# A change to a kernel

A Trainium2 kernel in Tile for eight cores. Each change is traced through the code before it is run; then its result is given, and at the end why.

## The inputs

From the reference program:

~~~python
kernel_name = 'mk_xattn_ffn_d1_seqx_r4_cf50e4'
~~~

The reference program's inputs, by name, type and shape, before any split over the cores:

~~~text
x: bfloat16 [2, 1024, 256]
ctx_1024: bfloat16 [2, 77, 256]
mask_1xSxS2_ff0: bfloat16 [1, 1024, 77]
L0_xattn_kernel_q: bfloat16 [256, 256]
L0_xattn_bias_q: bfloat16 [256]
L0_xattn_kernel_k: bfloat16 [256, 256]
L0_xattn_bias_k: bfloat16 [256]
L0_xattn_kernel_v: bfloat16 [256, 256]
L0_xattn_bias_v: bfloat16 [256]
L0_ffn_gate_w: bfloat16 [256, 32]
L0_ffn_shared_gate_w: bfloat16 [256, 512]
L0_ffn_shared_up_w: bfloat16 [256, 512]
L0_ffn_shared_down_w: bfloat16 [512, 256]
L0_ffn_routed_gate_w: bfloat16 [32, 256, 512]
L0_ffn_routed_up_w: bfloat16 [32, 256, 512]
L0_ffn_routed_down_w: bfloat16 [32, 512, 256]
~~~

## The kernel

This version passes the check below.

~~~python
import contextlib
import concourse.bass as bass
import concourse.tile as tile
from concourse import mybir
BF = mybir.dt.bfloat16
F16 = mybir.dt.float16
F32 = mybir.dt.float32
MD = mybir.dt.float32r
I32 = mybir.dt.int32
U32 = mybir.dt.uint32
ALU = mybir.AluOpType
ACT = mybir.ActivationFunctionType
AX = mybir.AxisListType
DRAM = bass.MemoryType.DRAM
PSUM = bass.MemoryType.PSUM
EIGHT = ("core_a", "core_b", "hbm")
FOUR = ("core_b", "hbm")
GROUP = [list(range(8))]
NR = 5
NX = NR + 3
M64 = 1.5 * 2.0 ** 29
M128 = 1.5 * 2.0 ** 30
NKEY = 77
NK = 78
def input_shard_spec():
    return {
        "x": ("core_a", FOUR, None),
        "ctx_1024": ("core_a", None, None),
        "mask_1xSxS2_ff0": (None, FOUR, None),
    }
def kernel(tc, ins, outs):
    nc = tc.nc
    V, S, G, PE, SP = nc.vector, nc.scalar, nc.gpsimd, nc.tensor, nc.sync
    out = outs[0]
    pidv = nc.vector.partition_id()
    with (
        tc.tile_pool(name="cst", bufs=1) as cst,
        tc.tile_pool(name="wk", bufs=1) as wk,
        tc.tile_pool(name="rot", bufs=2) as rot,
        tc.tile_pool(name="dram", bufs=1, space=DRAM) as dp,
        tc.tile_pool(name="ps", bufs=2, space=PSUM) as ps,
        tc.manual_schedule(),
    ):
        def load(eng, shape, src, name, pool=cst):
            t = pool.tile(shape, BF, name=name)
            eng.dma_start(out=t[:], in_=src)
            return t
        wq = load(SP, [128, 2, 256], ins["L0_xattn_kernel_q"][:].rearrange("(k p) d -> p k d", p=128), "wq")
        ctx = load(SP, [NKEY, 256], ins["ctx_1024"][0], "ctx")
        wkk = load(SP, [128, 2, 256], ins["L0_xattn_kernel_k"][:].rearrange("(k p) d -> p k d", p=128), "wkk")
        x = load(SP, [128, 2, 256], ins["x"][0].rearrange("(t p) f -> p t f", p=128), "x")
        wv = load(SP, [128, 2, 256], ins["L0_xattn_kernel_v"][:].rearrange("(k p) d -> p k d", p=128), "wv")
        bvr = load(SP, [1, 256], ins["L0_xattn_bias_v"][:].unsqueeze(0), "bvr")
        mask = load(SP, [128, 2, NKEY], ins["mask_1xSxS2_ff0"][0].rearrange("(t p) f -> p t f", p=128), "mask")
        gw = load(SP, [128, 2, 32], ins["L0_ffn_gate_w"][:].rearrange("(k p) e -> p k e", p=128), "gw")
        sg = load(SP, [128, 2, 512], ins["L0_ffn_shared_gate_w"][:].rearrange("(k p) i -> p k i", p=128), "sg")
        su = load(SP, [128, 2, 512], ins["L0_ffn_shared_up_w"][:].rearrange("(k p) i -> p k i", p=128), "su")
        sd = load(SP, [128, 4, 256], ins["L0_ffn_shared_down_w"][:].rearrange("(k p) i -> p k i", p=128), "sd")
        rg = cst.tile([128, NR, 2, 512], BF, name="rg")
        ru = cst.tile([128, NR, 2, 512], BF, name="ru")
        rd = cst.tile([128, NR, 4, 256], BF, name="rd")
        pids = nc.sync.partition_id()
        def routed_load(r, names="gud", expert=None):
            e = pids * 4 + r if expert is None else expert
            for n in names:
                dst, src, k = {"g": (rg, "L0_ffn_routed_gate_w", 2), "u": (ru, "L0_ffn_routed_up_w", 2),
                               "d": (rd, "L0_ffn_routed_down_w", 4)}[n]
                SP.dma_start(out=dst[:, r], in_=ins[src][bass.ds(e, 1)].rearrange("o (k p) i -> p (o k) i", p=128))
        routed_load(0)
        routed_load(1)
        tinyo = wk.tile([128, 2], F32, name="tinyo")
        tiny = wk.tile([128, 2], F32, name="tiny")
        V.memset(tiny[:], 0.0)
        S.activation(tinyo[:], tiny[:], ACT.Exp)
        onesb = cst.tile([128, 128], BF, name="onesb")
        V.memset(onesb[:], 1.0)
        V.tensor_copy(tiny[:, 0:1], onesb[:, bass.ds(pidv, 1)])
        ident = cst.tile([128, 128], BF, name="ident")
        G.affine_select(out=ident[:], in_=onesb[:], compare_op=ALU.is_equal, fill=0.0, base=0,
                        pattern=[[-1, 128]], channel_multiplier=1)
        bkc = load(G, [128, 2], ins["L0_xattn_bias_k"][:].rearrange("(k p) -> p k", p=128), "bkc")
        bq = load(G, [128, 2], ins["L0_xattn_bias_q"][:].rearrange("(k p) -> p k", p=128), "bq")
        bvc = load(G, [128, 2], ins["L0_xattn_bias_v"][:].rearrange("(k p) -> p k", p=128), "bvc")
        negc = cst.tile([128, 2], BF, name="negc")
        V.memset(negc[:], -1.0 / 256.0)
        mhalf = cst.tile([128, 2], F32, name="mhalf")
        V.memset(mhalf[:], -0.5)
        ctxT = wk.tile([128, 2, NK], BF, name="ctxT")
        V.memset(ctxT[:, :, NKEY:NK], 0.0)
        p = wk.tile([128, 2, NK], MD, name="p")
        V.memset(p[:].bitcast(F32)[:, :, NKEY:NK], 0.0)
        identf = cst.tile([128, 128], MD, name="identf")
        V.tensor_copy(identf[:], ident[:])
        PARTS = ((0, 6), (6, 12), (12, 16))
        A1x = [wk.tile([128, 128, b - a], BF, name=f"A1x{a}") for a, b in PARTS]
        for A, (a, b) in zip(A1x[:2], PARTS):
            S.activation(A[:, 64:128], onesb[:, 0:64].unsqueeze(2).to_broadcast([128, 64, b - a]), ACT.Copy, scale=0.0)
        V.memset(A1x[2][:, 64:128], 0.0)
        ipi = cst.tile([128, 128], I32, name="ipi")
        G.iota(ipi[:], pattern=[[1, 128]], base=0, channel_multiplier=0)
        zerob = cst.tile([128, 128], BF, name="zerob")
        G.memset(zerob[:], 0.0)
        ntri = cst.tile([128, 128], BF, name="ntri")
        G.affine_select(out=ntri[:], in_=zerob[:], compare_op=ALU.is_gt, fill=-1.0, base=0,
                        pattern=[[1, 128]], channel_multiplier=-1)
        none = cst.tile([128, 128], BF, name="none")
        G.memset(none[:], -1.0)
        bkf = wk.tile([128, 2], F32, name="bkf")
        G.tensor_scalar(bkf[:], bkc[:], 1.0 / 16.0, None, op0=ALU.mult)
        tki = cst.tile([128, 16], I32, name="tki")
        G.iota(tki[:], pattern=[[128, 8], [1024, 2]], base=0, channel_multiplier=1)
        x8i = cst.tile([128, 8], I32, name="x8i")
        G.iota(x8i[:], pattern=[[32, 4], [8, 2]], base=0, channel_multiplier=0)
        m8 = cst.tile([128, 32, 8], F32, name="m8")
        iof = cst.tile([128, 32], F32, name="iof")
        tkf = cst.tile([128, 16], F32, name="tkf")
        iop = cst.tile([128, 128, 8], BF, name="iop")
        t1i = cst.tile([128, 8, 4], I32, name="t1i")
        id4 = wk.tile([128, 4], F32, name="id4")
        xall = dp.tile([2048, 256], BF, name="xall")
        mall = wk.tile([128, 8, 36], F16, name="mall")
        sall = wk.tile([128, 8, 2], F32, name="sall")
        dall = dp.tile([4 * 1024 + 4 * 512, 256], BF, name="dall")
        fall = [wk.tile([128, 8, 256], BF, name=f"fall{t}") for t in range(2)]
        cc = tc.collective(replica_groups=GROUP, sems=6 + NX, shared_outs=[
            xall[:], mall[:], sall[:], dall[:], fall[0][:], fall[1][:]]).__enter__()
        sems = list(cc.sems)
        def bcast(dst, src, pattern, acquire):
            sem = sems.pop()
            inc = cc.remote_dma_broadcast_einops(dst, src, remote_sem=sem, repeat=pattern)
            cc.wait_inc(sem, inc, acquire=[acquire])
        def small(shape, dtype=F32, name="sm", tag="sm"):
            return ps.tile(shape, dtype, name=name, tag=tag)
        def fill(dst, n):
            for _ in range(n):
                PE.matmul(dst, lhsT=onesb[:, :dst.shape[0]], rhs=onesb[:, :dst.shape[-1]], start=True, stop=True)
        wps = small([128, 128], F32, "wps", tag="d")
        fill(wps[:], 18)
        wmp = small([128, 2], F32, "wmp", tag="g")
        for j in range(2):
            for k in range(2):
                PE.matmul(wmp[:, j:j + 1], lhsT=wq[:, k, j * 128:(j + 1) * 128], rhs=negc[:, 0:1],
                          start=k == 0, stop=k == 1)
        ctp = small([128, 2, 80], BF, "ctp")
        for k in range(2):
            PE.transpose(ctp[:, k, :NKEY], ctx[:, k * 128:(k + 1) * 128], ident[:NKEY, :NKEY])
        wqps = [small([128, 256], BF, "wqp", tag="ud"[j]) for j in range(2)]
        for j in range(2):
            for k in range(2):
                PE.transpose(wqps[j][:, k * 128:(k + 1) * 128], wq[:, k, j * 128:(j + 1) * 128], ident[:])
        wmn = wk.tile([128, 2], F32, name="wmn")
        wqT = wk.tile([128, 2, 256], MD, name="wqT")
        V.tensor_copy(wmn[:], wmp[:])
        S.copy(ctxT[:, :, :NKEY], ctp[:, :, :NKEY])
        S.activation(wqT[:, 0, :], wqps[0][:], ACT.Identity, bias=wmn[:, 0:1])
        V.tensor_scalar(wqT[:, 1, :], wqps[1][:], wmn[:, 1:2], None, op0=ALU.add)
        kpps = [small([128, NK], F32, "kpp", tag="gu"[j]) for j in range(2)]
        fill(kpps[0][:], 1)
        for j in range(2):
            for k in range(2):
                PE.matmul(kpps[j][:], lhsT=wkk[:, k, j * 128:(j + 1) * 128], rhs=ctxT[:, k, :],
                          start=k == 0, stop=k == 1)
        xp = small([128, 2, 256], BF, "xp")
        Ap = small([128, 2, NK], F32, "Ap", tag="d")
        fill(Ap[:].rearrange("p a b -> p (a b)")[:, 0:128], 3)
        for k in range(2):
            for t in range(2):
                PE.transpose(xp[:, k, t * 128:(t + 1) * 128], x[:, t, k * 128:(k + 1) * 128], ident[:])
        fill(Ap[:].rearrange("p a b -> p (a b)")[:, 0:128], 1)
        st1 = wk.tile([128, 2, 6], F32, name="st1")
        mv1 = wk.tile([128, 2, 2], F32, name="mv1")
        xT = wk.tile([128, 2, 256], BF, name="xT")
        kpT = [wk.tile([128, NK], MD, name=f"kpT{j}") for j in range(2)]
        S.activation(kpT[0][:], kpps[0][:], ACT.Identity, bias=bkf[:, 0:1], scale=1.0 / 16.0)
        V.tensor_scalar(kpT[1][:], kpps[1][:], 1.0 / 16.0, bkf[:, 1:2], op0=ALU.mult, op1=ALU.add)
        V.bn_stats(st1[:, 0, :], x[:, 0, :])
        V.bn_stats(st1[:, 1, :], x[:, 1, :])
        S.copy(xT[:], xp[:])
        for t in range(2):
            V.bn_aggr(mv1[:, t, :], st1[:, t, :])
        ve1 = wk.tile([128, 2], F32, name="ve1")
        V.tensor_scalar(ve1[:], mv1[:, :, 1], 1e-5, None, op0=ALU.add)
        bqb = wk.tile([128, 2, 128], MD, name="bqb")
        G.tensor_copy(bqb[:], bq[:].unsqueeze(2).to_broadcast([128, 2, 128]))
        bvf = wk.tile([128, 2], F32, name="bvf")
        G.tensor_copy(bvf[:], bvc[:])
        rstd1 = wk.tile([128, 2], F32, name="rstd1")
        G.tensor_tensor(rstd1[:], ve1[:], mhalf[:], op=ALU.pow)
        xc = wk.tile([128, 2, 256], F32, name="xc")
        for t in range(2):
            G.tensor_scalar(xc[:, t, :], x[:, t, :], mv1[:, t, 0:1], None, op0=ALU.subtract)
        G.tensor_scalar(iop[:], ipi[:].unsqueeze(2).to_broadcast([128, 128, 8]), -63.5, None, op0=ALU.add)
        G.memset(m8[:], 1.0)
        G.memset(m8[:, :, 0:1], 0.0)
        G.iota(t1i[:], pattern=[[128, 8], [1024, 4]], base=64, channel_multiplier=0)
        for k in range(2):
            for j in range(2):
                PE.matmul(Ap[:, k, :], lhsT=wqT[:, j, k * 128:(k + 1) * 128], rhs=kpT[j][:],
                          start=j == 0, stop=j == 1)
        gsp = small([128, 32], F32, "gsp", tag="d")
        for k in range(2):
            PE.matmul(gsp[:], lhsT=onesb[:], rhs=gw[:, k, :], start=k == 0, stop=k == 1)
        S.copy(iof[:], ipi[:, 0:32])
        S.copy(tkf[:], tki[:])
        gc = wk.tile([128, 2, 32], MD, name="gc")
        gch = wk.tile([128, 2, 2, 32], BF, name="gch")
        for k in range(2):
            V.scalar_tensor_tensor(gc[:, k, :], in0=gsp[:], scalar=-1.0 / 256.0, in1=gw[:, k, :],
                                   op0=ALU.mult, op1=ALU.add)
        ccp = small([128, NK], F32, "ccp", tag="g")
        for j in range(2):
            PE.matmul(ccp[:], lhsT=bqb[:, j, :], rhs=kpT[j][:], start=j == 0, stop=j == 1)
        Ah = wk.tile([128, 2, NK], BF, name="Ah")
        Al = wk.tile([128, 2, NK], BF, name="Al")
        S.copy(Ah[:], Ap[:])
        V.tensor_tensor(Al[:], Ap[:], Ah[:], op=ALU.subtract)
        cm = wk.tile([128, 2, NKEY], F32, name="cm")
        V.tensor_tensor(cm[:], mask[:], ccp[:, :NKEY].unsqueeze(1).to_broadcast([128, 2, NKEY]), op=ALU.add)
        vtp = small([128, 2, NK], F32, "vtp", tag="u")
        for j in range(2):
            for k in range(2):
                PE.matmul(vtp[:, j, :], lhsT=wv[:, k, j * 128:(j + 1) * 128], rhs=ctxT[:, k, :],
                          start=k == 0, stop=k == 1)
        vpT = wk.tile([128, 2, NK], MD, name="vpT")
        for j in range(2):
            S.activation(vpT[:, j, :], vtp[:, j, :], ACT.Identity, bias=bvf[:, j:j + 1])
        lgps = [small([128, NK], F32, "lgp") for t in range(2)]
        vpp = small([NK, 256], F32, "vpp", tag="g")
        fill(vpp[:, 0:128], 6)
        for t in range(2):
            for n, part in enumerate((Ah, Al)):
                for k in range(2):
                    PE.matmul(lgps[t][:], lhsT=xT[:, k, t * 128:(t + 1) * 128], rhs=part[:, k, :],
                              start=n == 0 and k == 0, stop=n == 1 and k == 1)
        for k in range(2):
            PE.matmul(vpp[:], lhsT=ctxT[:, k, :], rhs=wv[:, k, :], start=k == 0, stop=False)
        PE.matmul(vpp[:], lhsT=onesb[:1, :NK], rhs=bvr[:], start=False, stop=True)
        ptps = [small([NK, 128], F32, "ptp", tag="du"[t]) for t in range(2)]
        fill(ptps[0][:], 4)
        vgp = small([NK, 32], F32, "vgp", tag="g")
        for k in range(2):
            PE.matmul(vgp[:], lhsT=vpT[:, k, :], rhs=gc[:, k, :], start=k == 0, stop=k == 1)
        vgx = wk.tile([NK, 32], MD, name="vgx")
        psm = wk.tile([128, 2], F32, name="psm")
        lg = wk.tile([128, 2, NKEY], F32, name="lg")
        nmx = wk.tile([128, 2], F32, name="nmx")
        rsm = wk.tile([128, 2], F32, name="rsm")
        pT = wk.tile([NK, 2, 128], MD, name="pT")
        def logits(t):
            V.scalar_tensor_tensor(lg[:, t, :], in0=lgps[t][:, :NKEY], scalar=rstd1[:, t:t + 1], in1=cm[:, t, :],
                                   op0=ALU.mult, op1=ALU.add)
            if t == 0:
                V.tensor_copy(gch[:, 0], gc[:].bitcast(F32))
            else:
                V.tensor_tensor(gch[:, 1], gc[:].bitcast(F32), gch[:, 0], op=ALU.subtract)
            V.tensor_reduce(nmx[:, t:t + 1], lg[:, t, :], axis=AX.X, op=ALU.max, negate=True)
        def expo(t):
            S.activation(p[:, t, :NKEY], lg[:, t, :], ACT.Exp, bias=nmx[:, t:t + 1], scale=1.0,
                         accum_out=psm[:, t:t + 1])
        logits(0)
        logits(1)
        fill(ptps[0][:], 4)
        xgp = small([128, 2, 32], F32, "xgp", tag="sm")
        for t in range(2):
            for n in range(2):
                for k in range(2):
                    PE.matmul(xgp[:, t, :], lhsT=xT[:, k, t * 128:(t + 1) * 128], rhs=gch[:, n, k, :],
                              start=n == 0 and k == 0, stop=n == 1 and k == 1)
        xg = wk.tile([128, 2, 32], F32, name="xg")
        expo(0)
        S.copy(vgx[:], vgp[:])
        expo(1)
        S.copy(xg[:], xgp[:])
        vst = wk.tile([NK, 6], F32, name="vst")
        vmv = wk.tile([NK, 2], F32, name="vmv")
        vpx = wk.tile([NK, 258], MD, name="vpx")
        nvm = wk.tile([NK, 1], F32, name="nvm")
        V.bn_stats(vst[:], vpp[:])
        PE.matmul(ptps[0][:], lhsT=p[:, 0, :], rhs=identf[:], start=True, stop=True)
        PE.matmul(ptps[1][:], lhsT=p[:, 1, :], rhs=identf[:], start=True, stop=True)
        V.tensor_copy(pT[:, 0, :], ptps[0][:])
        V.reciprocal(rsm[:, 0:1], psm[:, 0:1])
        V.bn_aggr(vmv[:], vst[:])
        V.tensor_copy(pT[:, 1, :], ptps[1][:])
        V.tensor_scalar(nvm[:], vmv[:, 0:1], -1.0, None, op0=ALU.mult)
        V.reciprocal(rsm[:, 1:2], psm[:, 1:2])
        rtps = [small([128, 32], F32, "rtp", tag=("u", "sm")[t]) for t in range(2)]
        rl = wk.tile([128, 2, 32], F32, name="rl")
        mx8 = wk.tile([128, 2, 8], F32, name="mx8")
        ix8 = wk.tile([128, 2, 8], U32, name="ix8")
        def router(t):
            V.scalar_tensor_tensor(rl[:, t, :], in0=rtps[t][:], scalar=rsm[:, t:t + 1], in1=xg[:, t, :],
                                   op0=ALU.mult, op1=ALU.add)
        for t in range(2):
            PE.matmul(rtps[t][:], lhsT=pT[:, t, :], rhs=vgx[:], start=True, stop=True)
        router(0)
        S.activation(vpx[:, 0:256], vpp[:], ACT.Identity, bias=nvm[:, 0:1])
        V.tensor_copy(vpx[:, 256:258], vmv[:, 0:1].to_broadcast([NK, 2]))
        V.max(mx8[:, 0, :], rl[:, 0, :])
        router(1)
        V.max_index(ix8[:, 0, :], mx8[:, 0, :], rl[:, 0, :])
        V.max(mx8[:, 1, :], rl[:, 1, :])
        V.max_index(ix8[:, 1, :], mx8[:, 1, :], rl[:, 1, :])
        meta = wk.tile([128, 36], F16, name="meta")
        oh = wk.tile([128, 2, 32], BF, name="oh")
        V.tensor_tensor(oh[:], ix8[:, :, 0].unsqueeze(2).to_broadcast([128, 2, 32]),
                        iof[:].unsqueeze(1).to_broadcast([128, 2, 32]), op=ALU.is_equal)
        V.tensor_copy(meta[:, 0:2], ix8[:, :, 0])
        V.tensor_copy(id4[:], iof[:, bass.ds(pidv * 4, 4)])
        xb = cst.tile([128, 8], F32, name="xb")
        V.tensor_scalar(xb[:], x8i[:], id4[:, 0:1], 16.0, op0=ALU.add, op1=ALU.mult)
        ops_ = []
        fps3 = small([128, 128], F32, "fps3", tag="u")
        fill(fps3[:], 8)
        for t in range(2):
            op_ = small([128, 258], F32, "op_", tag="gd"[t])
            ops_.append(op_)
            PE.matmul(op_[:], lhsT=pT[:, t, :], rhs=vpx[:], start=True, stop=True)
        fill(fps3[:], 6)
        lrp = small([128, 3, 32], F32, "lrp", tag="u")
        PE.matmul(lrp[:, 0, :], lhsT=ntri[:], rhs=oh[:, 0, :], start=True, stop=False)
        PE.matmul(lrp[:, 0, :], lhsT=none[:], rhs=oh[:, 1, :], start=False, stop=True)
        PE.matmul(lrp[:, 1, :], lhsT=ntri[:], rhs=oh[:, 1, :], start=True, stop=True)
        PE.matmul(lrp[:, 2, :], lhsT=onesb[:], rhs=oh[:, 0, :], start=True, stop=False)
        PE.matmul(lrp[:, 2, :], lhsT=onesb[:], rhs=oh[:, 1, :], start=False, stop=True)
        fps = small([128, 128], F32, "fps")
        fill(fps[:], 56)
        x2 = wk.tile([128, 2, 256], F32, name="x2")
        x2b = wk.tile([128, 2, 256], BF, name="x2b")
        sq = wk.tile([128, 2, 256], BF, name="sq")
        vs2 = wk.tile([128, 2], F32, name="vs2")
        m2 = wk.tile([128, 2], F32, name="m2")
        def res2(t):
            V.scalar_tensor_tensor(x2[:, t, :], in0=ops_[t][:, 0:256], scalar=rsm[:, t:t + 1], in1=xc[:, t, :],
                                   op0=ALU.mult, op1=ALU.add)
            S.copy(x2b[:, t, :], x2[:, t, :])
        S.copy(meta[:, 4:36], lrp[:, 2, :])
        res2(0)
        lrj = wk.tile([128, 2, 32], F32, name="lrj")
        V.scalar_tensor_tensor(lrj[:], in0=lrp[:, 0:2, :], scalar=-63.5, in1=oh[:], op0=ALU.add, op1=ALU.mult)
        with nc.allow_low_precision(reason="one term is not zero, a multiple of 1/2 below 1024"):
            V.tensor_reduce(meta[:, 2:4], lrj[:], axis=AX.X, op=ALU.add)
        bcast(mall[:], meta[:], "R p f -> S p R f", mall[:])
        xv = xall[:].rearrange("(t c p) f -> t p c f", t=2, p=128)
        bcast(xv[0], x2b[:, 0:1, :], "R p a f -> S p (R a) f", xv[0])
        res2(1)
        bcast(xv[1], x2b[:, 1:2, :], "R p a f -> S p (R a) f", xv[1])
        G.memset(rg[0:1, 2, 0, 0:1], 0.0)
        routed_load(2, "g")
        for t in range(2):
            V.scalar_tensor_tensor(m2[:, t:t + 1], in0=ops_[t][:, 256:257], scalar=rsm[:, t:t + 1],
                                   in1=mv1[:, t, 0:1], op0=ALU.mult, op1=ALU.add)
        r5 = wk.tile([128, 8, 2, 5], F32, name="r5")
        S.activation(sq[:, 0, :], x2[:, 0, :], ACT.Square, accum_out=vs2[:, 0:1])
        S.copy(r5[:, :, :, 4], mall[:, :, 2:4])
        S.activation(sq[:, 1, :], x2[:, 1, :], ACT.Square, accum_out=vs2[:, 1:2])
        c32 = wk.tile([128, 32, 8], F32, name="c32")
        S.copy(c32[:], mall[:, :, 4:36].rearrange("p c e -> p e c"))
        ve2 = wk.tile([128, 2], F32, name="ve2")
        G.tensor_scalar(ve2[:], vs2[:], 1.0 / 256.0, 1e-5, op0=ALU.mult, op1=ALU.add)
        rstd2 = wk.tile([128, 2], F32, name="rstd2")
        G.tensor_tensor(rstd2[:], ve2[:], mhalf[:], op=ALU.pow)
        zz = wk.tile([128, 2], F32, name="zz")
        G.tensor_tensor(zz[:], mx8[:, :, 0], rstd2[:], op=ALU.mult)
        th = wk.tile([128, 2], F32, name="th")
        S.activation(th[:], zz[:], ACT.Tanh, scale=0.5)
        hb = [wk.tile([128, 256], BF, name=f"hb{t}") for t in range(2)]
        S.activation(hb[0][:], x2[:, 0, :], ACT.Copy, scale=rstd2[:, 0:1])
        sc = wk.tile([128, 2], F32, name="sc")
        G.tensor_scalar(sc[:], th[:], 1.0, 0.5, op0=ALU.add, op1=ALU.mult)
        G.tensor_tensor(sc[:], sc[:], rstd2[:], op=ALU.mult)
        G.memset(ru[0:1, 2, 0, 0:1], 0.0)
        routed_load(2, "u")
        bcast(sall[:], sc[:], "R p f -> S p R f", sall[:])
        G.memset(rg[0:1, 3, 0, 0:1], 0.0)
        routed_load(3, "g")
        S.activation(tinyo[:], hb[0][:, 0:2], ACT.Silu)
        cn4 = wk.tile([128, 4, 8], F32, name="cn4")
        oh4 = wk.tile([128, 8, 2, 4], F32, name="oh4")
        inc4 = wk.tile([128, 4, 8], F32, name="inc4")
        oh4f = oh4[:].rearrange("p c t e -> p (c t) e")
        w0 = wk.tile([128, 16, 4], F32, name="w0")
        rk = wk.tile([128, 16], F32, name="rk")
        b128 = wk.tile([128, 16], F32, name="b128")
        pos = wk.tile([128, 16], BF, name="pos")
        R0 = wk.tile([128, 16, 4], F16, name="R0")
        M = wk.tile([128, 16, 4], F32, name="M")
        Rs = wk.tile([128, 16, 4], F16, name="Rs")
        b4 = b128[:].unsqueeze(2).to_broadcast([128, 16, 4])
        V.tensor_copy(cn4[:], mall[:, :, bass.ds(pidv * 4 + 4, 4)].rearrange("p c e -> p e c"))
        V.tensor_tensor(oh4[:], mall[:, :, 0:2].unsqueeze(3).to_broadcast([128, 8, 2, 4]),
                        id4[:].unsqueeze(1).unsqueeze(1).to_broadcast([128, 8, 2, 4]), op=ALU.is_equal)
        V.tensor_tensor_scan(inc4[:].rearrange("p e c -> p (e c)"), m8[:, 0:4, :].rearrange("p e c -> p (e c)"),
                             cn4[:].rearrange("p e c -> p (e c)"), 0.0, op0=ALU.mult, op1=ALU.add)
        V.tensor_tensor(w0[:], oh4f, tkf[:].unsqueeze(2).to_broadcast([128, 16, 4]), op=ALU.mult)
        V.tensor_tensor(r5[:, :, :, 0:4], inc4[:].rearrange("p e c -> p c e").unsqueeze(2).to_broadcast([128, 8, 2, 4]),
                        oh4[:], op=ALU.mult)
        V.tensor_reduce(rk[:], r5[:].rearrange("p c t e -> p (c t) e"), axis=AX.X, op=ALU.add)
        V.tensor_scalar(b128[:], rk[:], M128, M128, op0=ALU.add, op1=ALU.subtract)
        V.tensor_tensor(pos[:], rk[:], b128[:], op=ALU.subtract)
        V.scalar_tensor_tensor(R0[:], in0=b4, scalar=0.0, in1=w0[:], op0=ALU.is_equal, op1=ALU.mult)
        def a1_part(A, pos_, n, w=128):
            a, b = PARTS[n]
            V.tensor_tensor(A[n][:, 0:w], iop[:, 0:w, 0:b - a], pos_[:, a:b].unsqueeze(1).to_broadcast([128, w, b - a]),
                            op=ALU.is_equal)
        def bycol(dst, A, R):
            for (a, b), An in zip(PARTS, A):
                for c in range(a, b):
                    PE.matmul(dst[:], lhsT=An[:, :, c - a], rhs=R[:, c, :], start=c == 0, stop=c == 15)
        A1 = [wk.tile([128, 128, b - a], BF, name=f"A1{a}") for a, b in PARTS]
        for n in range(3):
            a1_part(A1, pos, n)
        fps2 = small([128, 128], F32, "fps")
        ixp = small([128, 4], F32, "ixp")
        bycol(ixp, A1, R0)
        e32 = wk.tile([128, 32, 8], F32, name="e32")
        V.tensor_tensor_scan(e32[:].rearrange("p e c -> p (e c)"), m8[:].rearrange("p e c -> p (e c)"),
                             c32[:].rearrange("p e c -> p (e c)"), 0.0, op0=ALU.mult, op1=ALU.add)
        idx = wk.tile([128, 4], U32, name="idx")
        V.tensor_copy(idx[:], ixp[:])
        V.scalar_tensor_tensor(M[:], in0=b4, scalar=0.0, in1=oh4f, op0=ALU.is_equal, op1=ALU.mult)
        n32 = wk.tile([128, 32], F32, name="n32")
        v32 = wk.tile([128, 32], F32, name="v32")
        y32 = wk.tile([128, 32], F32, name="y32")
        V.tensor_scalar(n32[:], e32[:, :, 7], -96.5, M64, op0=ALU.add, op1=ALU.add)
        V.tensor_scalar(n32[:], n32[:], M64, 0.0, op0=ALU.subtract, op1=ALU.max)
        V.tensor_tensor_scan(v32[:], onesb[:, 0:32], n32[:], 0.0, op0=ALU.mult, op1=ALU.add)
        V.tensor_tensor(Rs[:].rearrange("p (c t) e -> p c t e", t=2), M[:].rearrange("p (c t) e -> p c t e", t=2),
                        sall[:].unsqueeze(3).to_broadcast([128, 8, 2, 4]), op=ALU.mult)
        gts = {}
        def width(r):
            return 128 if r < 4 else 64
        def gather(r, ix):
            Gt = rot.tile([width(r), 256], BF, name="Gt" if r < 4 else "Gx", bufs=4 if r < 4 else 1)
            G.indirect_dma_start(out=Gt[:], out_offset=None, in_=xall[:],
                                 in_offset=bass.IndirectOffsetOnAxis(ap=ix, axis=0))
            gts[r] = Gt
        for r, gate, n in ((0, ru[0:1, 3, 0, 0:1], (3, "u")), (1, rd[0:1, 2, 0, 0:1], (2, "d")),
                           (2, rd[0:1, 3, 0, 0:1], (3, "d")), (3, None, None)):
            gather(r, idx[:, r:r + 1])
            if gate is not None:
                G.memset(gate, 0.0)
                routed_load(*n)
        class Block:
            def find(self, j):
                self.j = j
                eo = rot.tile([128, 32], F32, name="eo")
                V.tensor_scalar(eo[:], v32[:], xb[:, 2 * j:2 * j + 1], None, op0=ALU.is_le)
                if j == 0:
                    V.tensor_tensor(y32[:], v32[:], n32[:], op=ALU.subtract)
                self.eos = rot.tile([128, 1], F32, name="eos")
                V.tensor_reduce(self.eos[:], eo[:], axis=AX.X, op=ALU.add)
                self.eoi = rot.tile([128, 1], I32, name="eoi")
                V.tensor_scalar(self.eoi[:], self.eos[:], 31.0, None, op0=ALU.min)
                ohx = rot.tile([128, 32], F32, name="ohx")
                V.tensor_scalar(ohx[:], iof[:], self.eos[:, 0:1], None, op0=ALU.is_equal)
                self.ohx = ohx
            def sums(self):
                ohx = self.ohx
                xx = rot.tile([128, 9, 32], F32, name="xx")
                V.tensor_tensor(xx[:, 0:8, :], e32[:].rearrange("p e c -> p c e"),
                                ohx[:].unsqueeze(1).to_broadcast([128, 8, 32]), op=ALU.mult)
                V.tensor_tensor(xx[:, 8, :], y32[:], ohx[:], op=ALU.mult)
                self.x9 = rot.tile([128, 9], F32, name="x9")
                V.tensor_reduce(self.x9[:], xx[:], axis=AX.X, op=ALU.add)
            def place(self):
                j = self.j
                self.pos = rot.tile([128, 16], BF, name="posx")
                rx = rot.tile([128, 8, 2], F32, name="rx")
                om = rot.tile([128, 8, 2], F32, name="om")
                bx = rot.tile([128, 8, 2], F32, name="bx")
                bt = rot.tile([128, 1], F32, name="bt")
                V.tensor_tensor(rx[:], mall[:, :, 2:4], self.x9[:, 0:8].unsqueeze(2).to_broadcast([128, 8, 2]), op=ALU.add)
                V.tensor_scalar(om[:], mall[:, :, 0:2], self.eos[:, 0:1], None, op0=ALU.is_equal)
                V.tensor_tensor(bt[:], xb[:, 2 * j + 1:2 * j + 2], self.x9[:, 8:9], op=ALU.subtract)
                V.tensor_scalar(bx[:], rx[:], 32.0, M64, op0=ALU.add, op1=ALU.add)
                V.tensor_scalar(bx[:], bx[:], M64, None, op0=ALU.subtract)
                V.tensor_tensor(self.pos[:], rx[:].rearrange("p c t -> p (c t)"), bx[:].rearrange("p c t -> p (c t)"),
                                op=ALU.subtract)
                V.scalar_tensor_tensor(om[:], in0=bx[:], scalar=bt[:, 0:1], in1=om[:], op0=ALU.is_equal, op1=ALU.mult)
                self.R = rot.tile([128, 16, 2], F16, name="Rx")
                omf = om[:].rearrange("p c t -> p (c t)")
                V.tensor_tensor(self.R[:, :, 0], omf, tkf[:], op=ALU.mult)
                V.tensor_tensor(self.R[:, :, 1], omf, sall[:].rearrange("p c t -> p (c t)"), op=ALU.mult)
                self.A = A1x
            def part(self, n):
                a1_part(self.A, self.pos, n, 64)
            def columns(self):
                self.ixx = small([128, 2], F32, "ixx")
                bycol(self.ixx, self.A, self.R)
            def out(self, r):
                ix = rot.tile([64, 1], U32, name="ixu")
                V.tensor_copy(ix[:], self.ixx[0:64, 0:1])
                V.tensor_copy(scs[0:64, 4:5], self.ixx[0:64, 1:2])
                gather(r, ix[:])
            def load(self):
                ev = nc.sync.value_load(self.eoi[0:1, 0:1], min_val=0, max_val=31)
                routed_load(4, expert=ev)
        def ffn_gu(xT_, wg, wu, w=128):
            gp = ps.tile([128, 4, w], F32, name="gp", tag="g")
            up = ps.tile([128, 4, w], F32, name="up", tag="u")
            for m in range(4):
                for k in range(2):
                    PE.matmul(gp[:, m, :], lhsT=wg(k, m), rhs=xT_[:, k, :], start=k == 0, stop=k == 1)
            for m in range(4):
                for k in range(2):
                    PE.matmul(up[:, m, :], lhsT=wu(k, m), rhs=xT_[:, k, :], start=k == 0, stop=k == 1)
            return gp, up
        def ffn_h(gp, up, w=128):
            gs = rot.tile([128, 4, w], BF, name=f"gs{w}", bufs=3 if w == 128 else 1)
            S.activation(gs[:], gp[:], ACT.Silu)
            hT = rot.tile([128, 4, w], BF, name=f"hT{w}", bufs=4 if w == 128 else 1)
            V.tensor_tensor(hT[:], gs[:], up[:], op=ALU.mult)
            return hT
        def ffn_d(hT, wd, w=128):
            dps = small([w, 256], F32, "dps", tag="d")
            for m in range(4):
                PE.matmul(dps[:], lhsT=hT[:, m, :], rhs=wd(m), start=m == 0, stop=m == 3)
            return dps
        h2T = wk.tile([128, 2, 2, 128], BF, name="h2T")
        def h2_(t):
            h2p = small([128, 2, 128], BF, "h2p")
            for k in range(2):
                PE.transpose(h2p[:, k, :], hb[t][:, k * 128:(k + 1) * 128], ident[:])
            S.copy(h2T[:, t], h2p[:])
        h2_(0)
        scs = wk.tile([128, NR], F32, name="scs")
        dgs = [wk.tile([128, 128], F16, name=f"dg{r}") for r in range(NR)]
        def mkdg(r):
            w = width(r)
            S.activation(dgs[r][0:w, 0:w], ident[0:w, 0:w], ACT.Copy, scale=scs[0:w, r:r + 1])
        basef = wk.tile([128, 2, 256], F32, name="basef")
        def base(t, dps):
            V.scalar_tensor_tensor(basef[:, t, :], in0=dps[:], scalar=m2[:, t:t + 1], in1=x2[:, t, :],
                                   op0=ALU.add, op1=ALU.add)
        fill(fps2[:], 12)
        ixs = small([128, 4], F32, "ixs")
        bycol(ixs, A1, Rs)
        sw = (lambda k, m: sg[:, k, m * 128:(m + 1) * 128], lambda k, m: su[:, k, m * 128:(m + 1) * 128])
        sgu = ffn_gu(h2T[:, 0, :, :], *sw)
        blk = Block()
        blk.find(0)
        V.tensor_copy(scs[:, 0:4], ixs[:])
        blk.sums()
        toti = wk.tile([128, 1], I32, name="toti")
        S.copy(toti[:], v32[:, 31:32])
        blk.load()
        mkdg(0)
        mkdg(1)
        blk.place()
        for n in range(3):
            blk.part(n)
        shT = ffn_h(*sgu)
        tab = wk.tile([128, 3, 32], F32, name="tab")
        ow = wk.tile([128, 2, 3, 32], F32, name="ow")
        owr = wk.tile([128, 2, 3], F32, name="owr")
        ork = wk.tile([128, 2], F32, name="ork")
        ob = wk.tile([128, 2], F32, name="ob")
        od = wk.tile([128, 2], F32, name="od")
        orow = wk.tile([128, 2], U32, name="orow")
        def own_tab():
            V.tensor_copy(tab[:, 0, :], e32[:, :, bass.ds(pidv, 1)].rearrange("p e o -> p (e o)"))
            G.tensor_copy(tab[:, 1, :], t1i[:].rearrange("p a b -> p (a b)"))
            G.tensor_scalar(tab[:, 2, :], y32[:], 3968.0 + 64.0, None, op0=ALU.add)
            G.tensor_tensor(ow[:], oh[:].unsqueeze(2).to_broadcast([128, 2, 3, 32]),
                            tab[:].unsqueeze(1).to_broadcast([128, 2, 3, 32]), op=ALU.mult)
        own_ops = [
            lambda: V.tensor_reduce(owr[:], ow[:], axis=AX.X, op=ALU.add),
            lambda: V.tensor_tensor(ork[:], owr[:, :, 0], meta[:, 2:4], op=ALU.add),
            lambda: V.tensor_scalar(ob[:], ork[:], M128, M128, op0=ALU.add, op1=ALU.subtract),
            lambda: V.tensor_tensor(od[:], owr[:, :, 2], owr[:, :, 1], op=ALU.subtract),
            lambda: V.scalar_tensor_tensor(od[:], in0=ob[:], scalar=0.0, in1=od[:], op0=ALU.is_gt, op1=ALU.mult),
            lambda: V.tensor_tensor(od[:], od[:], owr[:, :, 1], op=ALU.add),
            lambda: V.scalar_tensor_tensor(od[:], in0=ork[:], scalar=-0.5, in1=od[:], op0=ALU.add, op1=ALU.add),
            lambda: V.tensor_copy(orow[:], od[:]),
        ]
        def own(n):
            for _ in range(min(n, len(own_ops))):
                own_ops.pop(0)()
        gTs, gus, hTs = {}, {}, {}
        def tp_(r):
            w = width(r)
            tp = small([128, 2, w], F32, "tp")
            for k in range(2):
                PE.matmul(tp[:, k, :], lhsT=gts[r][:, k * 128:(k + 1) * 128], rhs=dgs[r][0:w, 0:w], start=True, stop=True)
            gT = rot.tile([128, 2, w], BF, name=f"gT{w}", bufs=3 if r < 4 else 1)
            S.copy(gT[:], tp[:])
            gTs[r] = gT
        def gu_(r):
            gus[r] = ffn_gu(gTs[r], lambda k, m: rg[:, r, k, m * 128:(m + 1) * 128],
                            lambda k, m: ru[:, r, k, m * 128:(m + 1) * 128], width(r))
        def h_(r):
            hTs[r] = ffn_h(*gus[r], width(r))
        def d_(r, j=0):
            w = width(r)
            dps = ffn_d(hTs[r], lambda m: rd[:, r, m, :], w)
            dsb = rot.tile([w, 256], BF, name=f"dsb{w}", bufs=3 if r < 4 else 1)
            S.copy(dsb[:], dps[:])
            first = r * 1024 + j * 512
            drow = dall[first:first + 8 * w, :]
            bcast(drow.rearrange("(c p) f -> p c f", p=w), dsb[:].unsqueeze(1), "R p o f -> S p (R o) f", drow)
        def more():
            nblk = nc.values_load(toti[0:1, 0:1], min_val=0, max_val=2048)
            with contextlib.ExitStack() as stack:
                for j in range(1, 4):
                    stack.enter_context(tc.If(nblk > 512 * j))
                    blk = Block()
                    blk.find(j)
                    blk.sums()
                    blk.load()
                    blk.place()
                    for n in range(3):
                        blk.part(n)
                    blk.columns()
                    blk.out(4)
                    mkdg(4)
                    tp_(4)
                    gu_(4)
                    h_(4)
                    d_(4, j)
        fill(fps2[:], 2)
        tp_(0)
        mkdg(2)
        mkdg(3)
        gu_(0)
        h_(0)
        tp_(1)
        blk.columns()
        blk.out(4)
        mkdg(4)
        for r in range(NR):
            if r + 2 < 4:
                tp_(r + 2)
            if r + 1 < NR:
                gu_(r + 1)
                h_(r + 1)
            if r == 1:
                own_tab()
            if r == 2:
                tp_(4)
            d_(r)
            if r > 1:
                own(4)
        base(0, ffn_d(shT, lambda m: sd[:, m, :]))
        more()
        S.activation(hb[1][:], x2[:, 1, :], ACT.Copy, scale=rstd2[:, 1:2])
        h2_(1)
        base(1, ffn_d(ffn_h(*ffn_gu(h2T[:, 1, :, :], *sw)), lambda m: sd[:, m, :]))
        own(99)
        Fs = []
        for t in range(2):
            F = rot.tile([128, 256], BF, name="F")
            Fs.append(F)
            G.indirect_dma_start(out=F[:], out_offset=None, in_=dall[:],
                                 in_offset=bass.IndirectOffsetOnAxis(ap=orow[:, t:t + 1], axis=0))
        for t in range(2):
            fin = rot.tile([128, 256], BF, name="fin")
            V.tensor_tensor(fin[:], Fs[t][:], basef[:, t, :], op=ALU.add)
            bcast(fall[t][:], fin[:], "R p f -> S p R f", fall[t][:])
            SP.dma_start(out=out[:].flatten_outer_dims().rearrange("(c t p) f -> t p c f", t=2, p=128)[t],
                         in_=fall[t][:])
~~~

## The check

Each version is built for the chip and then run in the instruction-level simulator with its race detector on. The run must end, and the outputs must be finite and agree with the reference within bounds. A version can fail by a data race, a semaphore race, a deadlock, NaN or inf, wrong values, a read of memory that it has not written, or a refusal by the build. The simulator fills memory that was never written with NaN and refuses most reads of bytes that still belong to an earlier tile. Tile gives a tile its slot at its first write; tiles of one tag take their slots in the order in which the code first writes them, while other ready work may be reordered; a deadlock over slots is found when the kernel is built.

## Change 1, to the kernel above

~~~diff
--- before.py
+++ after.py
@@ -544,12 +544,8 @@
         blk.sums()
         toti = wk.tile([128, 1], I32, name="toti")
         S.copy(toti[:], v32[:, 31:32])
-        blk.load()
         mkdg(0)
         mkdg(1)
-        blk.place()
-        for n in range(3):
-            blk.part(n)
         shT = ffn_h(*sgu)
         tab = wk.tile([128, 3, 32], F32, name="tab")
         ow = wk.tile([128, 2, 3, 32], F32, name="ow")
@@ -620,20 +616,26 @@
                     d_(4, j)
         fill(fps2[:], 2)
         tp_(0)
+        more()
+        blk.load()
+        blk.place()
         mkdg(2)
         mkdg(3)
         gu_(0)
+        for n in range(3):
+            blk.part(n)
         h_(0)
         tp_(1)
-        blk.columns()
-        blk.out(4)
-        mkdg(4)
         for r in range(NR):
             if r + 2 < 4:
                 tp_(r + 2)
             if r + 1 < NR:
                 gu_(r + 1)
                 h_(r + 1)
+            if r == 0:
+                blk.columns()
+                blk.out(4)
+                mkdg(4)
             if r == 1:
                 own_tab()
             if r == 2:
@@ -642,7 +644,6 @@
             if r > 1:
                 own(4)
         base(0, ffn_d(shT, lambda m: sd[:, m, :]))
-        more()
         S.activation(hb[1][:], x2[:, 1, :], ACT.Copy, scale=rstd2[:, 1:2])
         h2_(1)
         base(1, ffn_d(ffn_h(*ffn_gu(h2T[:, 1, :, :], *sw)), lambda m: sd[:, m, :]))
~~~

### Trace

1. The hunks, in order.
 - Hunk 1 removes `blk.load()`, `blk.place()` and the three `blk.part(n)` from between `S.copy(toti...)` and `shT = ffn_h(*sgu)`.
 - Hunk 2 puts `more()`, `blk.load()` and `blk.place()` after `tp_(0)`, and the parts after `gu_(0)`. It moves `blk.columns()`, `blk.out(4)` and `mkdg(4)` from before the loop into trip r = 0. It touches rot tags eos, eoi, x9, posx, Rx, Gx, gT64, gs64, hT64, dsb64; PSUM tags sm, g, u, d; `rg/ru/rd[:, 4]`, `A1x`, `scs[:, 4]`, `dgs[4]`.
 - Hunk 3 removes the late `more()`.

2. Names. `more` is called after its definition, as are `d_`, `tp_`, `gu_` and `h_`. Its `blk = Block()` is local, so the outer `blk` keeps j = 0. Its `gts[4]`, `gTs[4]`, `gus[4]` and `hTs[4]` are replaced later: `blk.out(4)` at r = 0, `tp_(4)` at r = 2, `gu_(4)` and `h_(4)` at r = 3, `d_(4)` at r = 4. Each replacement precedes its reader.

3. Does `more()` read anything not yet written? `toti` comes from `S.copy(toti[:], v32[:, 31:32])`, earlier. `y32` is written in `find(0)`, also earlier. `e32`, `mall`, `sall`, `xb`, `tkf` and `iop` are earlier too. `A1x` columns 64:128 were zeroed at the start, and `part` writes only 0:64. `rg[:, r]` with r = 4 is filled by each block's own `blk.load()`. Nothing is missing.

4. Do rot slots deadlock? Outer `eos` is read by `place()` (`self.eos[:, 0:1]`), `eoi` by `load()`, `x9` by `place()`, all now after `more()`. Each tag has bufs=2, and `more()` writes three further tiles: j = 1, 2, 3. With j = 0 holding one slot, j = 1 takes the other. Its last reads are the `blk.load()` and `place()` inside its own body, before the next `tc.If`. If slots rotated strictly, j = 2 would need j = 0's slot and the build would find a cycle.

5. Which allocation applies? Slots are taken from a pool of free ones. The passing schedule is consistent only with that: hT128 has bufs=4 and is written as shT, h0, h1, h2, h3. At r = 2, h3 is written while shT is still awaiting `base(0, ...)`, which follows `d_(3)` on PE. Strict rotation would make h3 wait for shT and PE wait for h3. A free pool gives h3 the slot of h0, released by `d_(0)`. Likewise j = 2 and j = 3 take the slot that j = 1 released, and two slots suffice.

6. One-slot tags: Gx, gT64, gs64, hT64 and dsb64. At entry to `more()` no width-64 tile is live. Each nested block reads its Gx in `tp_(4)`, its gT64 in `gu_(4)`, its hT64 in `d_(4, j)`, before the next block writes. The main block follows at r = 0 and later, so these are free.

7. PSUM, four tags of two banks. At `more()`, sgu's g and u tiles have been read by `ffn_h(*sgu)`; `ixs` by the scs copy; `fps2` has had its last fill; tp(0) is read by `S.copy(gT...)`. At r = 0 the sm order is tp(2), then ixx; tp(2)'s reader is issued before `columns()`, and `out(4)` reads ixx before tp(3). No circular need appears.

8. Overwrites. `rg[:, 4]`, `A1x`, `scs[:, 4]` and `dgs[4]` are now written first by `more()` and afterwards by the main block. These are tracked tile accesses, so the later write waits for the earlier readers. The main `A1x` parts are read by `columns()` at r = 0.

9. Semaphores. `sems=6 + NX` is 14. Pops: mall, two xv, sall, two fall = 6; `d_` 0..4 = 5; `more` 3 = 8; total 14. The order of popping changes, but each transfer keeps its own one, and all cores share the same program. `toti` derives from globally shared counts, so all cores take the same branch.

10. Destinations. `first = r * 1024 + j * 512`: j = 0 gives 4096..4607, j = 1 gives 4608..5119, j = 3 ends at 6144, the size of `dall`. The final gathers still follow every `d_`.

11. Forecast: the riskiest new access is `self.eos`/`x9` held across the conditional blocks. It is closed by the release of j = 1's tiles inside their own body and by allocation from free slots. No certain fault remains; a pass is expected.

Verdict before the run: it passes the check (chance of passing: 80 in 100).

### Result

The version deadlocked.

~~~text
concourse.bass_interp.DeadlockException: Deadlock detected!
Tile eos_736 (needed by I-733, BassTileConditionalBlock from kernel.py::600) is waiting for a slot of tag 'eos' (without tag= or offset=, a tile's tag is its name) of pool 'rot' (bufs=2); only 1 of that tag's slots is held (by eos_685), but this control-flow block can't start until as many are free as its body uses.
If the tiles on a line above must be live at the same time, raise bufs= for their tag or give some of them another tag.
Core 0, ins I-1049, InstTensorLoad from kernel.py::497 deadlocked waiting for instruction I-733, BassTileConditionalBlock from kernel.py::600 to start in instruction I-1049
Core 0, ins I-1051, InstRegisterAlu from kernel.py::497 deadlocked waiting for instruction I-1049, InstTensorLoad from kernel.py::497 to start in instruction I-1051
Core 0, ins I-1053, InstRegisterAlu from kernel.py::497 deadlocked waiting for instruction I-1051, InstRegisterAlu from kernel.py::497 to start in instruction I-1053
Core 0, ins I-1057, InstDMACopy from kernel.py::68 deadlocked waiting for instruction I-812, InstMatmult from kernel.py::504 to complete in instruction I-1057
Core 0, ins I-1057, InstDMACopy from kernel.py::68 deadlocked w
~~~

## Trying a fix

Steps 4 and 5 judged this point and called it safe: a free pool does let j = 2 and j = 3 reuse slots inside the body. But the message says that the block I-733 cannot start until as many slots of `eos` are free as its body uses. One of two is held, by eos_685, so the body must need both. The holder is likely the tile of `blk.find(0)`: its last reader, `blk.place()`, now follows `more()`, while the block waits for its release. Change 1 set this off by putting `more()` before `blk.load()` and `blk.place()`. The outer `eoi` and `x9` are held over the block in the same way. The message is cut after I-1057. One repair is to enter `more()` with none of these tiles live. Finding block 0 after `more()` cures all three tags; a larger bufs= would need the body's count. `y32`, which the arms read, must still come first.

~~~diff
--- before.py
+++ after.py
@@ -447,6 +447,4 @@
                 eo = rot.tile([128, 32], F32, name="eo")
                 V.tensor_scalar(eo[:], v32[:], xb[:, 2 * j:2 * j + 1], None, op0=ALU.is_le)
-                if j == 0:
-                    V.tensor_tensor(y32[:], v32[:], n32[:], op=ALU.subtract)
                 self.eos = rot.tile([128, 1], F32, name="eos")
                 V.tensor_reduce(self.eos[:], eo[:], axis=AX.X, op=ALU.add)
@@ -539,8 +537,6 @@
         sw = (lambda k, m: sg[:, k, m * 128:(m + 1) * 128], lambda k, m: su[:, k, m * 128:(m + 1) * 128])
         sgu = ffn_gu(h2T[:, 0, :, :], *sw)
-        blk = Block()
-        blk.find(0)
+        V.tensor_tensor(y32[:], v32[:], n32[:], op=ALU.subtract)
         V.tensor_copy(scs[:, 0:4], ixs[:])
-        blk.sums()
         toti = wk.tile([128, 1], I32, name="toti")
         S.copy(toti[:], v32[:, 31:32])
@@ -618,4 +614,7 @@
         tp_(0)
         more()
+        blk = Block()
+        blk.find(0)
+        blk.sums()
         blk.load()
         blk.place()
~~~

At `more()` no tile of `eos`, `eoi`, `x9` or any other rot tag of the body is live, and the readers of the earlier PSUM tiles all stand before it. `y32` is written before the arms and before `own_tab()`. The semaphore count stays 14. The remaining risk is a second fault hidden by the deadlock, in the early conditional block beside the collectives or in a PSUM slot; the order shows none. Chance of passing: 82 in 100.

The patched version passed the check.

The run confirms that entering `more()` with no `eos`, `eoi` or `x9` tile live lets the block start; no run tested those tags singly, and the patched version was not run on a chip. The patch cures the fault for the check and keeps the early `more()`. It gives up having block 0's `find` and `sums` done ahead of the conditional. Larger `bufs` for the three tags would be another place to mend.

## Why change 1 failed

A control-flow block is admitted as a unit, and the message itself gives the rule: as many slots of a tag must be free as the body uses. The three `tc.If` are entered on one `ExitStack`, so the body of the outermost holds all three `find` calls. In the passing kernel `blk.load()` and `blk.place()` stood before `more()`, so block 0's slots were released before the conditional.

On a chip. The build stops while the instructions are being ordered, so no program exists and nothing reaches a chip.

The trace in hindsight. Steps 4 and 5 went wrong. Step 4 let j = 1 take the one free slot and counted on its release, since its last reads are "inside its own body, before the next `tc.If`"; step 5 concluded that "two slots suffice". The reads are where step 4 puts them, but both steps counted slots tile by tile, as for straight-line code, and not the slots that the whole body needs free before it starts. `stack.enter_context(tc.If(nblk > 512 * j))` keeps every If open until the loop ends.

Step 5's hT128 argument concerns straight-line code and does not decide whether a control-flow block may start. Counting the tiles live on entry (`eos`, `eoi`, `x9`: one each) against the body's use of each two-slot tag would have exposed the risk. The patched version makes all three counts zero.

Step 11 named the right access and closed it with the wrong rule. Step 1's tag list also left out `eo`, `ohx`, `xx`, `rx`, `om`, `bx`, `bt` and `ixu`. The recounts in steps 9 and 10 (14 semaphores, end at row 6144) hold.

To carry over. When a Tile conditional is moved ahead of a tile's last reader, add the slots held on entry by tiles that the body does not use to those the whole body, nested Ifs included, uses of the same tag, and compare the sum with `bufs`. Here, with `bufs=2`, the body writes three `eos` tiles and needs two slots free: the passing kernel starts it with none held, and the failing build would not start it with one free. One held plus two used exceeds two, and a release inside the body comes too late to let the block start.
